# A change to a kernel

A Trainium2 kernel in Tile. Each change is traced through the code before it is run; then its result is given, and at the end why.

## The inputs

The reference program's inputs, by name, type and shape:

~~~text
x: float32 [1, 128, 512]
ctx_2048: float32 [1, 12544, 512]
L0_xattn_ln_w: float32 [512]
L0_xattn_ln_b: float32 [512]
L0_xattn_wq: float32 [2048, 512]
L0_xattn_wq_scale: float32 []
L0_xattn_q_in_scale: float32 [512]
L0_xattn_wqx: float32 [2048, 512]
L0_xattn_wqx_scale: float32 []
L0_xattn_qx_in_scale: float32 [512]
L0_xattn_wk: float32 [1024, 512]
L0_xattn_wk_scale: float32 []
L0_xattn_k_in_scale: float32 [512]
L0_xattn_wv: float32 [1024, 512]
L0_xattn_wv_scale: float32 []
L0_xattn_v_in_scale: float32 [512]
L0_xattn_w_kv_x: float32 [2048, 512]
L0_xattn_qln_w: float32 [128]
L0_xattn_qln_b: float32 [128]
L0_xattn_kln_w: float32 [128]
L0_xattn_kln_b: float32 [128]
L0_xattn_qxln_w: float32 [128]
L0_xattn_qxln_b: float32 [128]
L0_xattn_kxln_w: float32 [128]
L0_xattn_kxln_b: float32 [128]
L0_xattn_wproj: float32 [512, 4096]
L0_xattn_proj_w_scale: float32 []
L0_xattn_proj_in_scale: float32 []
L0_xattn_proj_smooth: float32 [4096]
L0_attn_ln_g: float32 [512]
L0_attn_ln_b: float32 [512]
L0_attn_Wq: float32 [512, 512]
L0_attn_bq: float32 [512]
L0_attn_Wk: float32 [512, 512]
L0_attn_bk: float32 [512]
L0_attn_Wv: float32 [512, 512]
L0_attn_bv: float32 [512]
L0_attn_Wo: float32 [512, 512]
L0_attn_bo: float32 [512]
L0_ffn_wg: float32 [32, 512]
L0_ffn_w1: float32 [32, 512, 192]
L0_ffn_v1: float32 [32, 512, 192]
L0_ffn_w2: float32 [32, 192, 512]
~~~

## The kernel

This version passes the check below. Parts that the changes do not touch are left out, as marked.

~~~python
import math
from contextlib import ExitStack
import concourse.bass as bass
import concourse.tile as tile
from concourse import mybir
from concourse.masks import make_identity
from concourse._compat import with_exitstack
F32 = mybir.dt.float32
BF16 = mybir.dt.bfloat16
U16 = mybir.dt.uint16
AF = mybir.ActivationFunctionType
ALU = mybir.AluOpType
AX = mybir.AxisListType
PSUM = bass.MemoryType.PSUM
P = 128
H = 512
NK = H // P
S = 128
T = 12544
NH, G, D = 16, 8, 128
CH = 512
E, F, FH = 32, 192, 96
AH, AD = 16, 32
EPS = 1e-5
FP8_MAX = 448.0
_COLS = {}
# ... lines 27 to 35 left out
NCOL = _n
_SCAL = ("wq", "wqx", "wk", "wv", "pw", "pin")
# ... lines 38 to 61 left out
):
    nc = tc.nc
    scale = 1.0 / math.sqrt(D)
    keep = ctx.enter_context(tc.tile_pool(name="keep", bufs=1))
    small = ctx.enter_context(tc.tile_pool(name="small", bufs=4))
    chunks = [(t0, min(CH, T - t0)) for t0 in range(0, T, CH)]
    NCH = len(chunks)
    HS = 2 * S
    x_sb = keep.tile([S, H], F32, name="x_sb")
    nc.sync.dma_start(out=x_sb, in_=x)
    colt = keep.tile([P, NCOL], F32, name="colt")
    nc.sync.dma_start(out=colt, in_=cols)
    sc = keep.tile([P, 6], F32, name="sc")
    nc.sync.dma_start(out=sc, in_=scal.partition_broadcast(P))
    def col(name, k=0):
        c0, _ = _COLS[name]
        return colt[:, c0 + k : c0 + k + 1]
    def scl(name):
        i = _SCAL.index(name)
        return sc[:, i : i + 1]
    ident = keep.tile([P, P], F32, name="ident")
    make_identity(nc, ident)
    mhalf = keep.tile([P, 8], F32, name="mhalf")
    nc.gpsimd.memset(mhalf, -0.5)
    ones = keep.tile([P, P], F32, name="ones")
    nc.gpsimd.memset(ones, 1.0)
    fold = keep.tile([P, 32], F32, name="fold")
    nc.vector.tensor_tensor(fold, ident[:, 0:32], ident[:, 32:64], ALU.add)
    nc.vector.tensor_tensor(fold, fold, ident[:, 64:96], ALU.add)
    nc.vector.tensor_tensor(fold, fold, ident[:, 96:128], ALU.add)
    nc.vector.tensor_scalar(fold, fold, 1.0 / D, None, ALU.mult)
    rcol = keep.tile([P, NCOL], F32, name="rcol")
    c0 = _COLS["q_in"][0]
    nc.vector.reciprocal(rcol[:, c0 : c0 + 16], colt[:, c0 : c0 + 16])
    c1 = _COLS["smooth"][0]
    nc.vector.reciprocal(rcol[:, c1 : c1 + 32], colt[:, c1 : c1 + 32])
    qxT = keep.tile([P, NH, S], F32, name="qxT")
    qb = keep.tile([S, NH], F32, name="qb")
    catq = keep.tile([P, NH, S], BF16, name="catq")
    def stream_of(pool, stream):
        loaded, taken = [], [0]
        def load_ahead():
            i = len(loaded)
            if i < len(stream):
                t = pool.tile([P, NK, H], F32, tag="w", name=f"w_{i}")
                nc.sync.dma_start(out=t, in_=stream[i])
                loaded.append(t)
        def next_w():
            t = loaded[taken[0]]
            taken[0] += 1
            return t
        return load_ahead, next_w
    def rstd(var, n, tag):
        v = small.tile([P, n], F32, tag=f"ve{tag}", name=f"ve{tag}")
        nc.gpsimd.tensor_scalar(v, var, EPS, None, ALU.add)
        r = small.tile([P, n], F32, tag=f"rs{tag}", name=f"rs{tag}")
        nc.gpsimd.tensor_tensor(r, v, mhalf[:, :n], ALU.pow)
        return r
    def norm_heads(dst, src):
        st = small.tile([P, 4, 6], F32, tag="st4", name="st4")
        mv = small.tile([P, 4, 2], F32, tag="mv4", name="mv4")
# ... lines 123 to 132 left out
    def norm_rows(dst, src):
        st = small.tile([P, 6], F32, tag="st1", name="st1")
        mv = small.tile([P, 2], F32, tag="mv1", name="mv1")
        nc.vector.bn_stats(st, src)
        nc.vector.bn_aggr(mv, st)
        rs = rstd(mv[:, 1:2], 1, "1")
        nc.vector.tensor_scalar(dst, src, mv[:, 0:1], rs, ALU.subtract, ALU.mult)
    def quantise(pool, dst, src, rname, k0):
        r0 = _COLS[rname][0] + k0
        t = pool.tile([P, 4, S], F32, tag="qz_t", name="qz_t")
        for k in range(4):
            nc.vector.tensor_scalar(
                t[:, k, :], src[:, k, :], rcol[:, r0 + k : r0 + k + 1], FP8_MAX,
                ALU.mult, ALU.min,
            )
        y = pool.tile([P, 4, S], BF16, tag="qz_y", name="qz_y")
        nc.vector.tensor_scalar(y, t, -FP8_MAX, None, ALU.max)
        e = pool.tile([P, 4, S], U16, tag="qz_e", name="qz_e")
        nc.vector.tensor_single_scalar(e, y.bitcast(U16), 0x7F80, ALU.bitwise_and)
        m = pool.tile([P, 4, S], F32, tag="qz_m", name="qz_m")
        nc.vector.tensor_scalar(m, e.bitcast(BF16), 2.0**-6, 1.5 * 2.0**20, ALU.max, ALU.mult)
        z = pool.tile([P, 4, S], F32, tag="qz_t", name="qz_z")
        nc.vector.tensor_tensor(z, y, m, ALU.add)
        nc.vector.tensor_tensor(dst, z, m, ALU.subtract)
    def transposed(pool, src):
        ps = pool.tile([P, 4, S], F32, tag="ps", name="ps_t")
        for k in range(4):
            nc.tensor.transpose(ps[:, k, :], src[:, k * P : (k + 1) * P], ident)
        return ps
    main = ExitStack()
    wkvp = main.enter_context(tc.tile_pool(name="wkvp", bufs=1))
    ctxp = main.enter_context(tc.tile_pool(name="ctxp", bufs=2))
    wkv = wkvp.tile([P, NK, 2 * G * D], F32, name="wkv")
    ctx_v = ctxT.rearrange("(k p) t -> p k t", p=P)
    ctx_tiles = {}
    def load_ctx(c):
        t0, n = chunks[c]
        t = ctxp.tile([P, NK, CH], F32, tag="ctx", name=f"ctx_{c}")
        nc.sync.dma_start(out=t[:, :, :n], in_=ctx_v[:, :, t0 : t0 + n])
        ctx_tiles[c] = t
    with tc.tile_pool(name="wst", bufs=4) as wst, tc.tile_pool(name="pre", bufs=2) as pre, tc.tile_pool(
        name="pre1", bufs=1
    ) as pre1, tc.tile_pool(name="pre_ps", bufs=6, space=PSUM) as pps:
        stream = []
        for src, n in ((wqxT, 4), (wkT, 2), (wvT, 2), (wqT, 4)):
            v = src.rearrange("(k p) o -> p k o", p=P)
            stream += [v[:, :, i * H : (i + 1) * H] for i in range(n)]
        load_ahead, next_w = stream_of(wst, stream)
        for _ in range(4):
            load_ahead()
        xn = pre.tile([S, H], F32, tag="xn", name="xn")
        norm_rows(xn, x_sb)
        xnn = pre.tile([S, H], F32, tag="xn", name="xnn")
        norm_rows(xnn, xn)
        ps = transposed(pps, xnn)
        lnT = pre1.tile([P, NK, S], F32, name="lnT")
        for k in range(NK):
            nc.vector.tensor_scalar(
                lnT[:, k, :], ps[:, k, :], col("ln_w", k), col("ln_b", k), ALU.mult, ALU.add
            )
        xq = {}
        for nm in ("qx_in", "k_in", "v_in", "q_in"):
            t = pre1.tile([P, NK, S], F32, name=f"x_{nm}")
# ... lines 196 to 199 left out
        def project(xs, w):
            ps = pps.tile([S, H], F32, tag="ps", name="ps_p")
            for k in range(NK):
                nc.tensor.matmul(ps, lhsT=xs[:, k, :], rhs=w[:, k, :], start=k == 0, stop=k == NK - 1)
            return ps
        def project_norm(xs, sname, wname, bname, dstT):
            ps = project(xs, next_w())
            load_ahead()
            t = pre.tile([S, H], F32, tag="pn", name="pn")
            nc.scalar.activation(t, ps, AF.Copy, scale=scl(sname))
            n = pre.tile([S, H], F32, tag="pnn", name="pnn")
            norm_heads(n, t)
            pt = transposed(pps, n)
            nc.scalar.activation(dstT, pt, AF.Identity, bias=col(bname), scale=col(wname))
        psb = pps.tile([S, NH], F32, tag="ps", name="ps_b")
        for i in range(4):
            qraw = pre.tile([P, 4, S], F32, tag="qT", name="qraw")
            project_norm(xq["qx_in"], "wqx", "qxln_w", "qxln_b", qraw)
            nc.vector.tensor_scalar(
                qxT[:, 4 * i : 4 * i + 4, :], qraw, col("kxln_w"), None, ALU.mult
            )
            for j in range(4):
                nc.tensor.matmul(
                    psb[:, 4 * i + j : 4 * i + j + 1], lhsT=qraw[:, j, :], rhs=col("kxln_b"),
                    start=True, stop=True,
                )
        nc.vector.tensor_copy(qb, psb)
        for k in range(NK):
            nc.sync.dma_start(out=wkv[:, k, :], in_=wkvT[k * P : (k + 1) * P, :])
        load_ctx(0)
        for k in range(NK):
            wk4 = wkv[:, k, : G * D].rearrange("p (g d) -> p g d", d=D)
            wm = small.tile([P, G], F32, tag="wm", name="wm")
            nc.vector.tensor_reduce(wm, wk4, AX.X, ALU.add)
            nc.vector.tensor_scalar(wm, wm, 1.0 / D, None, ALU.mult)
            nc.vector.tensor_tensor(
                wk4, wk4, wm[:, :, None].to_broadcast([P, G, D]), ALU.subtract
            )
        kT = pre1.tile([P, G, S], F32, name="kT")
        for i in range(2):
            project_norm(xq["k_in"], "wk", "kln_w", "kln_b", kT[:, 4 * i : 4 * i + 4, :])
        vv = pre1.tile([S, G * D], F32, name="vv")
        for i in range(2):
            ps = project(xq["v_in"], next_w())
            load_ahead()
            nc.scalar.activation(vv[:, i * H : (i + 1) * H], ps, AF.Copy, scale=scl("wv"))
        for i in range(4):
            qT = pre.tile([P, 4, S], F32, tag="qT", name="qT")
            project_norm(xq["q_in"], "wq", "qln_w", "qln_b", qT)
            pss = pps.tile([S, 4, S], F32, tag="ps", name="ps_s")
            for j in range(4):
                nc.tensor.matmul(
                    pss[:, j, :], lhsT=qT[:, j, :], rhs=kT[:, 2 * i + j // 2, :], start=True, stop=True
                )
            mx = small.tile([S, 4], F32, tag="mx", name="mx")
            nc.vector.tensor_reduce(mx, pss, AX.X, ALU.max)
            nb = small.tile([S, 4], F32, tag="nb4", name="nb4")
            nc.vector.tensor_scalar(nb, mx, -scale, None, ALU.mult)
            pe = pre.tile([S, 4, S], F32, tag="pe", name="pe")
            sm = small.tile([S, 4], F32, tag="sm", name="sm")
# ... lines 260 to 264 left out
            rl = small.tile([S, 4], F32, tag="rl4", name="rl4")
            nc.vector.reciprocal(rl, sm)
            for j in range(4):
                nc.vector.tensor_scalar(pe[:, j, :], pe[:, j, :], rl[:, j : j + 1], None, ALU.mult)
            pt = transposed(pps, pe.rearrange("p j t -> p (j t)"))
            peT = pre.tile([S, 4, S], F32, tag="peT", name="peT")
            nc.scalar.copy(peT, pt)
            po = pps.tile([P, 4, S], F32, tag="ps", name="ps_o")
            for a in range(2):
                g = 2 * i + a
                nc.tensor.matmul(
                    po[:, 2 * a : 2 * a + 2, :], lhsT=vv[:, g * D : (g + 1) * D],
                    rhs=peT[:, 2 * a : 2 * a + 2, :], start=True, stop=True,
                )
            quantise(pre, catq[:, 4 * i : 4 * i + 4, :], po, "smooth", 4 * i)
    ol = [keep.tile([P, 2, HS], F32, name=f"ol{g}") for g in range(G)]
    mB = [keep.tile([P, 2, HS], F32, name=f"mB{j}") for j in range(G // 2)]
    with main:
        kvp = main.enter_context(tc.tile_pool(name="kv", bufs=1))
        sp = main.enter_context(tc.tile_pool(name="sp", bufs=9))
        tmp = main.enter_context(tc.tile_pool(name="tmp", bufs=2))
        ps_kv = main.enter_context(tc.tile_pool(name="ps_kv", bufs=2, space=PSUM))
        ps_s = main.enter_context(tc.tile_pool(name="ps_s", bufs=2, space=PSUM))
        ps_o = main.enter_context(tc.tile_pool(name="ps_o", bufs=1, space=PSUM))
        ps_t = main.enter_context(tc.tile_pool(name="ps_t", bufs=3, space=PSUM))
        KT = kvp.tile([P, G, CH], F32, name="KT")
        V = kvp.tile([P, CH // P, G * D], F32, name="V")
        rstds, prob, alpha, mrun = {}, {}, {}, [None] * (G // 2)
        def k_unit(c, g):
            n = chunks[c][1]
            ps = ps_kv.tile([P, CH], F32, tag="kv", name="k_ps")
            for k in range(NK):
                nc.tensor.matmul(
                    ps[:, :n], lhsT=wkv[:, k, g * D : (g + 1) * D], rhs=ctx_tiles[c][:, k, :n],
                    start=k == 0, stop=k == NK - 1,
                )
            if g % 2:
                nc.vector.tensor_copy(KT[:, g, :n], ps[:, :n])
            else:
                nc.scalar.copy(KT[:, g, :n], ps[:, :n])
        def k_sums(c, j):
            n = chunks[c][1]
            sq = tmp.tile([P, 2, CH], F32, tag="sq", name="sq")
            nc.scalar.activation(sq[:, :, :n], KT[:, 2 * j : 2 * j + 2, :n], AF.Square)
            r = tmp.tile([P, 2, CH // 32], F32, tag="sqr", name="sqr")
            for i in range(2):
                nc.vector.tensor_reduce(
                    r[:, i, : n // 32], sq[:, i, :n].rearrange("p (b i) -> p b i", i=32),
                    AX.X, ALU.add, apply_transpose=True,
                )
            return r
        def k_rstd(c, j, r):
            nt = chunks[c][1] // P
            ps = ps_t.tile([P, 2, CH // P], F32, tag="t", name="v_ps")
            rv = r.rearrange("p g (t b) -> p g t b", b=4)
            for b in range(4):
                nc.tensor.matmul(
                    ps[32 * b : 32 * b + 32, :, :nt], lhsT=fold, rhs=rv[:, :, :nt, b],
                    start=True, stop=True,
                )
            ve = small.tile([P, 2, CH // P], F32, tag="kve", name="kve")
            nc.vector.tensor_scalar(ve[:, :, :nt], ps[:, :, :nt], EPS, None, ALU.add)
            rs = small.tile([P, 2, CH // P], F32, tag="krs", name="krs")
            nc.gpsimd.tensor_tensor(
                rs[:, :, :nt], ve[:, :, :nt],
                mhalf.rearrange("p (g t) -> p g t", g=2)[:, :, :nt], ALU.pow,
            )
            rstds[c, 2 * j], rstds[c, 2 * j + 1] = rs[:, 0, :], rs[:, 1, :]
        def v_unit(c, u):
            t, nb = u // 2, u % 2
            ps = ps_kv.tile([P, H], F32, tag="kv", name="v_ps")
            for k in range(NK):
                nc.tensor.matmul(
                    ps, lhsT=ctx_tiles[c][:, k, t * P : (t + 1) * P],
                    rhs=wkv[:, k, G * D + nb * H : G * D + (nb + 1) * H],
                    start=k == 0, stop=k == NK - 1,
                )
            if nb:
                nc.vector.tensor_copy(V[:, t, nb * H : (nb + 1) * H], ps)
            else:
                nc.scalar.copy(V[:, t, nb * H : (nb + 1) * H], ps)
        def scores(c, g):
            nt = chunks[c][1] // P
            s = sp.tile([P, CH // P, HS], F32, tag="s", name="s")
            rs = rstds.pop((c, g))
            for t0 in range(0, nt, 2):
                ps = ps_s.tile([P, 2, HS], F32, tag="s", name="s_ps")
                for t in range(t0, t0 + 2):
                    nc.tensor.matmul(
                        ps[:, t - t0, :], lhsT=KT[:, g, t * P : (t + 1) * P],
                        rhs=qxT[:, 2 * g : 2 * g + 2, :], start=True, stop=True,
                    )
                for t in range(t0, t0 + 2):
                    nc.scalar.activation(
                        s[:, t, :], ps[:, t - t0, :], AF.Copy, scale=rs[:, t : t + 1]
                    )
            mx = tmp.tile([P, HS], F32, tag="mx", name="mx", bufs=4)
            nc.vector.tensor_reduce(mx, s[:, :nt, :].rearrange("p t c -> p c t"), AX.X, ALU.max)
            prob[g] = s
            return mx
        def max_rows(c, j, mx):
            ps = ps_t.tile([S, 4, P], F32, tag="t", name="m_ps")
            for i in range(4):
                nc.tensor.transpose(ps[:, i, :], mx[i // 2][:, (i % 2) * S : (i % 2 + 1) * S], ident)
            b = qb[:, 4 * j : 4 * j + 4]
            m = small.tile([S, 4], F32, tag=f"m{j}", name="m_new", bufs=2)
# ... lines 371 to 375 left out
            sh = small.tile([S, 4], F32, tag="sh", name="sh")
            nc.vector.tensor_tensor(sh, m, b, ALU.subtract)
            return sh
        def spread(c, j, sh):
            nt = chunks[c][1] // P
            ps = ps_t.tile([P, 2, HS], F32, tag="t", name="b_ps")
            for i in range(4):
                nc.tensor.transpose(
                    ps[:, i // 2, (i % 2) * S : (i % 2 + 1) * S],
                    sh[:, i : i + 1].to_broadcast([S, P]), ident,
                )
            for a in range(2):
                s = prob[2 * j + a]
                nc.vector.tensor_tensor(
                    s[:, :nt, :], s[:, :nt, :], ps[:, a, None, :].to_broadcast([P, nt, HS]),
                    ALU.subtract,
                )
                nc.scalar.activation(s[:, :nt, :], s[:, :nt, :], AF.Exp, scale=scale)
            if c:
                al = tmp.tile([P, 2, HS], F32, tag="al", name="al", bufs=G // 2 + 1)
                nc.vector.tensor_tensor(al, mB[j], ps, ALU.subtract)
                nc.scalar.activation(al, al, AF.Exp, scale=scale)
                alpha[j] = al
            nc.scalar.copy(mB[j], ps)
        def outputs(c, g):
            nt = chunks[c][1] // P
            s = prob.pop(g)
            ps = ps_o.tile([D, HS], F32, tag="o", name="o_ps")
            for t in range(nt):
                nc.tensor.matmul(
                    ps, lhsT=V[:, t, g * D : (g + 1) * D], rhs=s[:, t, :],
                    start=t == 0, stop=t == nt - 1,
                )
            sums = s[:, :nt, :].rearrange("p t c -> p c t")
            if c:
                al = alpha[g // 2]
                nc.gpsimd.tensor_tensor(
                    ol[g], ol[g], al[:, g % 2, None, :].to_broadcast([P, 2, HS]), ALU.mult
                )
                ls = tmp.tile([P, HS], F32, tag="ls", name="ls")
                nc.vector.tensor_reduce(ls, sums, AX.X, ALU.add)
                nc.gpsimd.tensor_tensor(ol[g][:, 1, :], ol[g][:, 1, :], ls, ALU.add)
                nc.vector.tensor_tensor(ol[g][:, 0, :], ol[g][:, 0, :], ps, ALU.add)
            else:
                nc.vector.tensor_reduce(ol[g][:, 1, :], sums, AX.X, ALU.add)
                nc.vector.tensor_copy(ol[g][:, 0, :], ps)
        def keys(c, others):
            sums = {}
            for g in range(G):
                k_unit(c, g)
                if g % 2:
                    sums[g // 2] = k_sums(c, g // 2)
                if g in (4, 6):
                    k_rstd(c, g // 2 - 2, sums.pop(g // 2 - 2))
                if others:
                    others(g)
            for j in range(2, 4):
                k_rstd(c, j, sums.pop(j))
        keys(0, None)
        for c in range(NCH):
            if c + 1 < NCH:
                load_ctx(c + 1)
            nv = 2 * chunks[c][1] // P
            mx, sh = {}, {}
            def maxima(u):
                if u >= 2 and u % 2 == 0 and u <= G:
                    j = u // 2 - 1
                    sh[j] = max_rows(c, j, (mx.pop(2 * j), mx.pop(2 * j + 1)))
                if u >= 3 and u % 2 and u <= G + 1:
                    j = (u - 3) // 2
                    spread(c, j, sh.pop(j))
            for g in range(G):
                mx[g] = scores(c, g)
                if g < nv:
                    v_unit(c, g)
                maxima(g)
            def others(g):
                maxima(G + g)
                outputs(c, g)
            if c + 1 < NCH:
                keys(c + 1, others)
            else:
                for g in range(G):
                    others(g)
    NB = 6
    with tc.tile_pool(name="wst2", bufs=4, reuse_waits="tile") as wst, tc.tile_pool(
        name="moe", bufs=NB, reuse_waits="tile"
    ) as moe, tc.tile_pool(name="post", bufs=2) as post, tc.tile_pool(name="post1", bufs=1) as post1:
        v = wprojT.rearrange("(b k p) o -> b p k o", p=P, k=NK)
        stream = [v[i] for i in range(8)]
        stream += [w.rearrange("(k p) o -> p k o", p=P) for w in (aWq, aWk, aWv, aWo)]
        load_ahead, next_w = stream_of(wst, stream)
        for _ in range(4):
            load_ahead()
        mask = post1.tile([P, P], F32, name="mask")
        nc.gpsimd.memset(mask, 0.0)
        nc.gpsimd.affine_select(
            out=mask, in_=mask, compare_op=ALU.is_ge, fill=-1e30, base=0,
            pattern=[[-1, P]], channel_multiplier=1,
        )
        def load_expert(e):
            gu = moe.tile([P, NK, 2, F], F32, tag="gu", name=f"gu_{e}")
            nc.sync.dma_start(out=gu[:, :, 0, :], in_=w1[e].rearrange("(k p) f -> p k f", p=P))
            nc.sync.dma_start(out=gu[:, :, 1, :], in_=v1[e].rearrange("(k p) f -> p k f", p=P))
            dn = moe.tile([FH, 2, H], F32, tag="dn", name=f"dn_{e}")
            nc.sync.dma_start(out=dn, in_=w2[e].rearrange("(a p) o -> p a o", p=FH))
            return gu, dn
        experts = {e: load_expert(e) for e in range(NB)}
        bvo = post1.tile([P, 2, H], F32, name="bvo")
        nc.sync.dma_start(out=bvo, in_=rows.partition_broadcast(P))
        wg = post1.tile([P, NK, E], F32, name="wg")
        nc.sync.dma_start(out=wg, in_=wgT.rearrange("(k p) e -> p k e", p=P))
        with tc.tile_pool(name="po_ps", bufs=3, space=PSUM) as pps, tc.tile_pool(
            name="po_s", bufs=1, space=PSUM
        ) as pss:
            psx = pps.tile([S, H], F32, tag="acc", name="ps_proj", bufs=1)
            def proj(blk, src):
                w = next_w()
                for k in range(4):
                    i = 4 * blk + k
                    nc.tensor.matmul(psx, lhsT=src[:, k, :], rhs=w[:, k, :], start=i == 0, stop=i == 31)
                load_ahead()
            for b in range(4):
                cq = post.tile([P, 4, S], F32, tag="cq", name="cq")
                nc.vector.tensor_copy(cq, catq[:, 4 * b : 4 * b + 4, :])
                proj(b, cq)
            for b in range(4):
                o = post.tile([P, 4, S], F32, tag="o", name="o")
                pl = pps.tile([P, 4 * S], F32, tag="ps", name="ps_sum")
                for a in range(2):
                    nc.tensor.matmul(
                        pl[:, a * HS : (a + 1) * HS], lhsT=ones, rhs=ol[2 * b + a][:, 1, :],
                        start=True, stop=True,
                    )
                rl = post.tile([P, 4 * S], F32, tag="rl", name="rl")
                nc.vector.reciprocal(rl, pl)
                for a in range(2):
                    nc.vector.tensor_tensor(
                        o[:, 2 * a : 2 * a + 2, :].rearrange("p h s -> p (h s)"), ol[2 * b + a][:, 0, :],
                        rl[:, a * HS : (a + 1) * HS], ALU.mult,
                    )
                cq = post.tile([P, 4, S], F32, tag="cq", name="cq")
                quantise(post, cq, o, "smooth", 16 + 4 * b)
                proj(4 + b, cq)
            ps2 = small.tile([P, 1], F32, tag="ps2", name="ps2")
            nc.vector.tensor_tensor(ps2, scl("pin"), scl("pw"), ALU.mult)
            x1 = post1.tile([S, H], F32, name="x1")
            nc.vector.scalar_tensor_tensor(x1, psx, ps2, x_sb, ALU.mult, ALU.add)
            xn = post.tile([S, H], F32, tag="xn", name="xn1")
            norm_rows(xn, x1)
            xnn = post.tile([S, H], F32, tag="xn", name="xnn1")
            norm_rows(xnn, xn)
            pt = transposed(pps, xnn)
            xT = post1.tile([P, NK, S], F32, name="xT1")
            for k in range(NK):
                nc.vector.tensor_scalar(
                    xT[:, k, :], pt[:, k, :], col("g", k), col("b", k), ALU.mult, ALU.add
                )
            qkT = []
            for nm in ("bq", "bk"):
                w = next_w()
                ps = pps.tile([P, NK, S], F32, tag="ps", name="ps_qk")
# ... lines 538 to 543 left out
                t = post1.tile([P, NK, S], F32, name=f"T_{nm}")
# ... lines 545 to 548 left out
            ps = pps.tile([S, H], F32, tag="ps", name="ps_v")
            for k in range(NK):
                nc.tensor.matmul(ps, lhsT=xT[:, k, :], rhs=w[:, k, :], start=k == 0, stop=k == NK - 1)
            va = post1.tile([S, H], F32, name="va")
            nc.vector.tensor_tensor(va, ps, bvo[:, 0, :], ALU.add)
            sps = pss.tile([S, 4, 4, S], F32, name="sps")
# ... lines 555 to 560 left out
            pe = post1.tile([S, 4, 4, S], F32, name="pe1")
            mx = post1.tile([S, 4, 4], F32, name="mx1")
            sm = post1.tile([S, 4, 4], F32, name="sm1")
            rl = post1.tile([S, 4, 4], F32, name="rl1")
# ... lines 565 to 580 left out
            pav = pps.tile([P, 4, S], F32, tag="acc", name="ps_av", bufs=1)
            for a in range(4):
                pt = transposed(pps, pe[:, a].rearrange("p j t -> p (j t)"))
                peT = post.tile([S, 4, S], F32, tag="peT", name="peT1")
# ... lines 585 to 591 left out
            avT = post1.tile([P, 4, S], F32, name="avT")
            nc.vector.tensor_copy(avT, pav)
            w = next_w()
            ps = pps.tile([S, H], F32, tag="ps", name="ps_wo")
            for k in range(NK):
                nc.tensor.matmul(ps, lhsT=avT[:, k, :], rhs=w[:, k, :], start=k == 0, stop=k == NK - 1)
            x2 = post1.tile([S, H], F32, name="x2")
            nc.vector.tensor_tensor(x2, ps, bvo[:, 1, :], ALU.add)
            nc.vector.tensor_tensor(x2, x2, x1, ALU.add)
        with tc.tile_pool(name="mo_t", bufs=2, space=PSUM) as mps, tc.tile_pool(
            name="mo_g", bufs=3, space=PSUM
        ) as gps, tc.tile_pool(name="mo_o", bufs=1, space=PSUM) as ops:
            xn = post.tile([S, H], F32, tag="xn", name="xn2")
            norm_rows(xn, x2)
            pt = transposed(mps, xn)
            xT = post1.tile([P, NK, S], F32, name="xT2")
            nc.vector.tensor_copy(xT, pt)
            pl = gps.tile([S, E], F32, tag="gu", name="ps_l")
            for k in range(NK):
                nc.tensor.matmul(pl, lhsT=xT[:, k, :], rhs=wg[:, k, :], start=k == 0, stop=k == NK - 1)
            lg = post1.tile([S, E], F32, name="lg")
            nc.vector.tensor_copy(lg, pl)
            top = post1.tile([S, 8], F32, name="top")
            nc.vector.max(top, lg)
            rest = post1.tile([S, E], F32, name="rest")
            nc.vector.match_replace(rest, top, lg, -3.0e38)
            sel = post1.tile([S, E], F32, name="sel")
            nc.vector.tensor_tensor(sel, rest, lg, ALU.not_equal)
            nm = small.tile([S, 1], F32, tag="nm", name="nm")
            nc.vector.tensor_scalar(nm, top[:, 0:1], -1.0, None, ALU.mult)
            ex = post1.tile([S, E], F32, name="ex")
            nc.scalar.activation(ex, lg, AF.Exp, bias=nm)
            wt = post1.tile([S, E], F32, name="wt")
            nc.vector.tensor_tensor(wt, ex, sel, ALU.mult)
            ws = small.tile([S, 1], F32, tag="ws", name="ws")
            nc.vector.tensor_reduce(ws, wt, AX.X, ALU.add)
            rw = small.tile([S, 1], F32, tag="rw", name="rw")
            nc.vector.reciprocal(rw, ws)
            nc.vector.tensor_scalar(wt, wt, rw, None, ALU.mult)
            acc = ops.tile([S, H], F32, name="moe_acc")
            def up(e):
                gu, _ = experts[e]
                ps = gps.tile([S, 2, F], F32, tag="gu", name="gu_ps")
# ... lines 635 to 638 left out
                sg = post.tile([S, F], F32, tag="sg", name="sg")
                nc.scalar.activation(sg, ps[:, 0, :], AF.Sigmoid)
                hh = post.tile([S, F], F32, tag="hh", name="hh")
# ... lines 642 to 646 left out
            def down(e, hh):
                _, dn = experts.pop(e)
                pt = mps.tile([FH, 2, S], F32, tag="ps", name="h_ps")
                for a in range(2):
                    nc.tensor.transpose(pt[:, a, :], hh[:, a * FH : (a + 1) * FH], ident)
                hT = post.tile([FH, 2, S], F32, tag="hT", name="hT")
                nc.scalar.copy(hT, pt)
                for a in range(2):
                    nc.tensor.matmul(
                        acc, lhsT=hT[:, a, :], rhs=dn[:, a, :],
                        start=e == 0 and a == 0, stop=e == E - 1 and a == 1,
                    )
# ... lines 659 to 665 left out
            y = post1.tile([S, H], F32, name="y")
            nc.vector.tensor_tensor(y, acc, x2, ALU.add)
            nc.sync.dma_start(out=out, in_=y)
def kernel(**inputs):
# ... lines 670 to 676 left out
    def by_partition(v):
        return v.reshape(-1, P).T
# ... lines 679 to 701 left out
    args = [
        nc.dram_tensor(k, v.shape, mybir.dt.from_np(v.dtype), kind="ExternalInput").ap()
        for k, v in arrays.items()
    ]
    args.append(nc.dram_tensor("out_0", (S, H), F32, kind="ExternalOutput").ap())
# ... lines 707 to 711 left out
~~~

## The check

Each version is built for the chip and then run in the instruction-level simulator with its race detector on. The run must end, and the outputs must be finite and agree with the reference within bounds. A version can fail by a data race, a semaphore race, a deadlock, NaN or inf, wrong values, a read of memory that it has not written, or a refusal by the build. The simulator fills memory that was never written with NaN and refuses most reads of bytes that still belong to an earlier tile. Tile gives a tile its slot at its first write; tiles of one tag take their slots in the order in which the code first writes them, while other ready work may be reordered; a deadlock over slots is found when the kernel is built. The race detector takes semaphore waits and drains, with what follows from them, as order. Queue order serves between TensorE's matmuls and transposes, except in the row-tile case below; on another engine it does not order a compute instruction's write after an earlier compute instruction's read, whatever the distance. It also counts as data races, when nothing orders them, two engines on one PSUM bank and 32-partition quadrant, reads included; two matmuls from different row tiles of one tiling mode into one bank and quadrant; and two Pool instructions in which different Q7 cores both read or both write the same 16 partitions, the cores being counted from each operand's start partition. A wait on an engine's compute instruction covers its earlier compute instructions. Most reads of SBUF or PSUM bytes last written under another tensor's name are refused, padding included.

## Change 1, to the kernel above

~~~diff
--- before.py
+++ after.py
@@ -67,8 +67,6 @@
     chunks = [(t0, min(CH, T - t0)) for t0 in range(0, T, CH)]
     NCH = len(chunks)
     HS = 2 * S
-    x_sb = keep.tile([S, H], F32, name="x_sb")
-    nc.sync.dma_start(out=x_sb, in_=x)
     colt = keep.tile([P, NCOL], F32, name="colt")
     nc.sync.dma_start(out=colt, in_=cols)
     sc = keep.tile([P, 6], F32, name="sc")
@@ -79,6 +77,8 @@
     def scl(name):
         i = _SCAL.index(name)
         return sc[:, i : i + 1]
+    x1c = keep.tile([S, H], F32, name="x1c")
+    nc.sync.dma_start(out=x1c, in_=x)
     ident = keep.tile([P, P], F32, name="ident")
     make_identity(nc, ident)
     mhalf = keep.tile([P, 8], F32, name="mhalf")
@@ -97,7 +97,9 @@
     nc.vector.reciprocal(rcol[:, c1 : c1 + 32], colt[:, c1 : c1 + 32])
     qxT = keep.tile([P, NH, S], F32, name="qxT")
     qb = keep.tile([S, NH], F32, name="qb")
-    catq = keep.tile([P, NH, S], BF16, name="catq")
+    ps2 = keep.tile([P, 1], F32, name="ps2")
+    nc.vector.tensor_tensor(ps2, sc[:, _SCAL.index("pin") : _SCAL.index("pin") + 1],
+                            sc[:, _SCAL.index("pw") : _SCAL.index("pw") + 1], ALU.mult)
     def stream_of(pool, stream):
         loaded, taken = [], [0]
         def load_ahead():
@@ -162,7 +164,8 @@
     main = ExitStack()
     wkvp = main.enter_context(tc.tile_pool(name="wkvp", bufs=1))
     ctxp = main.enter_context(tc.tile_pool(name="ctxp", bufs=2))
-    wkv = wkvp.tile([P, NK, 2 * G * D], F32, name="wkv")
+    wkv = wkvp.tile([P, NK, 2, 2 * H], F32, name="wkv")
+    wsum = [wkvp.tile([P, 2, 2 * H], F32, name=f"wsum{i}") for i in range(3)]
     ctx_v = ctxT.rearrange("(k p) t -> p k t", p=P)
     ctx_tiles = {}
     def load_ctx(c):
@@ -170,18 +173,45 @@
         t = ctxp.tile([P, NK, CH], F32, tag="ctx", name=f"ctx_{c}")
         nc.sync.dma_start(out=t[:, :, :n], in_=ctx_v[:, :, t0 : t0 + n])
         ctx_tiles[c] = t
-    with tc.tile_pool(name="wst", bufs=4) as wst, tc.tile_pool(name="pre", bufs=2) as pre, tc.tile_pool(
+    def mix_tokens(c):
+        h = chunks[c][1] // 2
+        t = ctx_tiles[c]
+        b11, b12 = t[:, 0:2, 0:h], t[:, 0:2, h : 2 * h]
+        b21, b22 = t[:, 2:4, 0:h], t[:, 2:4, h : 2 * h]
+        m = [
+            ctxp.tile([P, 2, CH // 2], F32, tag=f"mix{i}", name=f"mix{i}_{c}")[:, :, :h]
+            for i in range(3)
+        ]
+        t1, t2, t4 = m
+        nc.gpsimd.tensor_tensor(t1, b12, b11, ALU.subtract)
+        nc.gpsimd.tensor_tensor(t2, b22, t1, ALU.subtract)
+        nc.gpsimd.tensor_tensor(b12, b22, b12, ALU.subtract)
+        nc.gpsimd.tensor_tensor(t4, b21, t2, ALU.subtract)
+        mixed[c] = (b11, b21, b22, t4, t1, t2, b12)
+    mixed = {}
+    aw = [[wkv[:, 0:2, o, :], wkv[:, 2:4, o, :]] for o in range(2)]
+    mixed_w = (aw[0][0], aw[0][1], wsum[2], aw[1][1], wsum[0], wsum[1], aw[1][0])
+    def mix_weights():
+        s1, s2, s4 = wsum
+        nc.gpsimd.tensor_tensor(s1, aw[1][0], aw[1][1], ALU.add)
+        nc.gpsimd.tensor_tensor(s2, s1, aw[0][0], ALU.subtract)
+        nc.gpsimd.tensor_tensor(aw[1][0], aw[0][0], aw[1][0], ALU.subtract)
+        nc.gpsimd.tensor_tensor(s4, aw[0][1], s2, ALU.subtract)
+    with tc.tile_pool(name="wst", bufs=3) as wst, tc.tile_pool(name="pre", bufs=2) as pre, tc.tile_pool(
         name="pre1", bufs=1
     ) as pre1, tc.tile_pool(name="pre_ps", bufs=6, space=PSUM) as pps:
         stream = []
         for src, n in ((wqxT, 4), (wkT, 2), (wvT, 2), (wqT, 4)):
             v = src.rearrange("(k p) o -> p k o", p=P)
             stream += [v[:, :, i * H : (i + 1) * H] for i in range(n)]
+        v = wprojT.rearrange("(b k p) o -> b p k o", p=P, k=NK)
+        for i in range(4):
+            stream.insert(len(stream) - 3 + i, v[i])
         load_ahead, next_w = stream_of(wst, stream)
-        for _ in range(4):
+        for _ in range(3):
             load_ahead()
         xn = pre.tile([S, H], F32, tag="xn", name="xn")
-        norm_rows(xn, x_sb)
+        norm_rows(xn, x1c)
         xnn = pre.tile([S, H], F32, tag="xn", name="xnn")
         norm_rows(xnn, xn)
         ps = transposed(pps, xnn)
@@ -225,16 +255,27 @@
                 )
         nc.vector.tensor_copy(qb, psb)
         for k in range(NK):
-            nc.sync.dma_start(out=wkv[:, k, :], in_=wkvT[k * P : (k + 1) * P, :])
+            src = wkvT[k * P : (k + 1) * P, :]
+            src_k = src[:, : G * D].rearrange("p (u h o) -> p u h o", u=2, h=2)
+            for h in range(2):
+                nc.sync.dma_start(
+                    out=wkv[:, k, h, :H].rearrange("p (u o) -> p u o", u=2), in_=src_k[:, :, h, :]
+                )
+            nc.sync.dma_start(
+                out=wkv[:, k, :, H:], in_=src[:, G * D :].rearrange("p (h o) -> p h o", h=2)
+            )
         load_ctx(0)
         for k in range(NK):
-            wk4 = wkv[:, k, : G * D].rearrange("p (g d) -> p g d", d=D)
-            wm = small.tile([P, G], F32, tag="wm", name="wm")
-            nc.vector.tensor_reduce(wm, wk4, AX.X, ALU.add)
-            nc.vector.tensor_scalar(wm, wm, 1.0 / D, None, ALU.mult)
-            nc.vector.tensor_tensor(
-                wk4, wk4, wm[:, :, None].to_broadcast([P, G, D]), ALU.subtract
-            )
+            for h in range(2):
+                wk4 = wkv[:, k, h, :H].rearrange("p (g d) -> p g d", d=D)
+                wm = small.tile([P, 4], F32, tag="wm", name="wm")
+                nc.vector.tensor_reduce(wm, wk4, AX.X, ALU.add)
+                nc.vector.tensor_scalar(wm, wm, 1.0 / D, None, ALU.mult)
+                nc.vector.tensor_tensor(
+                    wk4, wk4, wm[:, :, None].to_broadcast([P, 4, D]), ALU.subtract
+                )
+        mix_weights()
+        mix_tokens(0)
         kT = pre1.tile([P, G, S], F32, name="kT")
         for i in range(2):
             project_norm(xq["k_in"], "wk", "kln_w", "kln_b", kT[:, 4 * i : 4 * i + 4, :])
@@ -243,6 +284,7 @@
             ps = project(xq["v_in"], next_w())
             load_ahead()
             nc.scalar.activation(vv[:, i * H : (i + 1) * H], ps, AF.Copy, scale=scl("wv"))
+        psx = pps.tile([S, H], F32, tag="acc", name="ps_core", bufs=1)
         for i in range(4):
             qT = pre.tile([P, 4, S], F32, tag="qT", name="qT")
             project_norm(xq["q_in"], "wq", "qln_w", "qln_b", qT)
@@ -276,35 +318,84 @@
                     po[:, 2 * a : 2 * a + 2, :], lhsT=vv[:, g * D : (g + 1) * D],
                     rhs=peT[:, 2 * a : 2 * a + 2, :], start=True, stop=True,
                 )
-            quantise(pre, catq[:, 4 * i : 4 * i + 4, :], po, "smooth", 4 * i)
+            cq = pre.tile([P, 4, S], F32, tag="cq", name="cq")
+            quantise(pre, cq, po, "smooth", 4 * i)
+            w = next_w()
+            for k in range(4):
+                nc.tensor.matmul(
+                    psx, lhsT=cq[:, k, :], rhs=w[:, k, :], start=i + k == 0, stop=i + k == 6
+                )
+            load_ahead()
+        nc.vector.scalar_tensor_tensor(x1c, psx, ps2, x1c, ALU.mult, ALU.add)
     ol = [keep.tile([P, 2, HS], F32, name=f"ol{g}") for g in range(G)]
     mB = [keep.tile([P, 2, HS], F32, name=f"mB{j}") for j in range(G // 2)]
     with main:
         kvp = main.enter_context(tc.tile_pool(name="kv", bufs=1))
-        sp = main.enter_context(tc.tile_pool(name="sp", bufs=9))
+        sp = main.enter_context(tc.tile_pool(name="sp", bufs=8))
         tmp = main.enter_context(tc.tile_pool(name="tmp", bufs=2))
-        ps_kv = main.enter_context(tc.tile_pool(name="ps_kv", bufs=2, space=PSUM))
-        ps_s = main.enter_context(tc.tile_pool(name="ps_s", bufs=2, space=PSUM))
-        ps_o = main.enter_context(tc.tile_pool(name="ps_o", bufs=1, space=PSUM))
-        ps_t = main.enter_context(tc.tile_pool(name="ps_t", bufs=3, space=PSUM))
+        ps_kv = main.enter_context(tc.tile_pool(name="ps_kv", bufs=3, space=PSUM))
+        ps_so = main.enter_context(tc.tile_pool(name="ps_so", bufs=3, space=PSUM))
+        ps_t = main.enter_context(tc.tile_pool(name="ps_t", bufs=2, space=PSUM))
         KT = kvp.tile([P, G, CH], F32, name="KT")
         V = kvp.tile([P, CH // P, G * D], F32, name="V")
         rstds, prob, alpha, mrun = {}, {}, {}, [None] * (G // 2)
-        def k_unit(c, g):
-            n = chunks[c][1]
-            ps = ps_kv.tile([P, CH], F32, tag="kv", name="k_ps")
-            for k in range(NK):
-                nc.tensor.matmul(
-                    ps[:, :n], lhsT=wkv[:, k, g * D : (g + 1) * D], rhs=ctx_tiles[c][:, k, :n],
-                    start=k == 0, stop=k == NK - 1,
-                )
-            if g % 2:
-                nc.vector.tensor_copy(KT[:, g, :n], ps[:, :n])
-            else:
-                nc.scalar.copy(KT[:, g, :n], ps[:, :n])
+        def unit(mm, view, d11, d12, d21, d22):
+            a = ps_kv.tile([P, CH], F32, tag="kv", name="a_ps")
+            b = ps_kv.tile([P, CH], F32, tag="kv", name="b_ps2")
+            c = ps_kv.tile([P, CH], F32, tag="kv", name="c_ps")
+            va, vb, vc = view(a), view(b), view(c)
+            def held(name):
+                t = tmp.tile([P, CH], F32, tag="u", name=name, bufs=3)
+                nc.scalar.copy(view(t), va)
+                return view(t)
+            mm(a, 0, True)
+            p1 = held("p1")
+            mm(b, 1, True)
+            nc.vector.tensor_tensor(d11, vb, p1, ALU.add)
+            yield
+            mm(a, 5, False)
+            u2 = held("u2")
+            mm(c, 4, True)
+            yield
+            mm(a, 6, False)
+            u3 = held("u3")
+            nc.vector.tensor_tensor(d22, vc, u3, ALU.add)
+            yield
+            mm(a, 3, False)
+            nc.scalar.copy(d21, va)
+            mm(c, 2, False)
+            nc.vector.tensor_tensor(d12, vc, u2, ALU.add)
+            yield
+        def k_unit(c, u):
+            h = chunks[c][1] // 2
+            def mm(ps, i, first):
+                w, x = mixed_w[i], mixed[c][i]
+                for j in range(2):
+                    for k in range(2):
+                        nc.tensor.matmul(
+                            ps[:, j * h : (j + 1) * h],
+                            lhsT=w[:, k, (2 * u + j) * D : (2 * u + j + 1) * D], rhs=x[:, k, :],
+                            start=first and j == k == 0, stop=j == k == 1, skip_group_check=True,
+                        )
+            o1, o2 = KT[:, 4 * u : 4 * u + 2, :], KT[:, 4 * u + 2 : 4 * u + 4, :]
+            return unit(
+                mm, lambda t: t[:, : 2 * h].rearrange("p (g t) -> p g t", g=2),
+                o1[:, :, 0:h], o1[:, :, h : 2 * h], o2[:, :, 0:h], o2[:, :, h : 2 * h],
+            )
+        def v_unit(c, v):
+            nt = chunks[c][1] // P
+            def mm(ps, i, first):
+                w, x = mixed_w[i], mixed[c][i]
+                for k in range(2):
+                    nc.tensor.matmul(
+                        ps, lhsT=x[:, k, v * P : (v + 1) * P], rhs=w[:, k, H : 2 * H],
+                        start=first and k == 0, stop=k == 1, skip_group_check=True,
+                    )
+            t1, t2 = V[:, v, :], V[:, nt // 2 + v, :]
+            return unit(mm, lambda t: t, t1[:, :H], t2[:, :H], t1[:, H:], t2[:, H:])
         def k_sums(c, j):
             n = chunks[c][1]
-            sq = tmp.tile([P, 2, CH], F32, tag="sq", name="sq")
+            sq = tmp.tile([P, 2, CH], F32, tag="sq", name="sq", bufs=1)
             nc.scalar.activation(sq[:, :, :n], KT[:, 2 * j : 2 * j + 2, :n], AF.Square)
             r = tmp.tile([P, 2, CH // 32], F32, tag="sqr", name="sqr")
             for i in range(2):
@@ -330,25 +421,12 @@
                 mhalf.rearrange("p (g t) -> p g t", g=2)[:, :, :nt], ALU.pow,
             )
             rstds[c, 2 * j], rstds[c, 2 * j + 1] = rs[:, 0, :], rs[:, 1, :]
-        def v_unit(c, u):
-            t, nb = u // 2, u % 2
-            ps = ps_kv.tile([P, H], F32, tag="kv", name="v_ps")
-            for k in range(NK):
-                nc.tensor.matmul(
-                    ps, lhsT=ctx_tiles[c][:, k, t * P : (t + 1) * P],
-                    rhs=wkv[:, k, G * D + nb * H : G * D + (nb + 1) * H],
-                    start=k == 0, stop=k == NK - 1,
-                )
-            if nb:
-                nc.vector.tensor_copy(V[:, t, nb * H : (nb + 1) * H], ps)
-            else:
-                nc.scalar.copy(V[:, t, nb * H : (nb + 1) * H], ps)
         def scores(c, g):
             nt = chunks[c][1] // P
             s = sp.tile([P, CH // P, HS], F32, tag="s", name="s")
             rs = rstds.pop((c, g))
             for t0 in range(0, nt, 2):
-                ps = ps_s.tile([P, 2, HS], F32, tag="s", name="s_ps")
+                ps = ps_so.tile([P, 2, HS], F32, tag="s", name="s_ps")
                 for t in range(t0, t0 + 2):
                     nc.tensor.matmul(
                         ps[:, t - t0, :], lhsT=KT[:, g, t * P : (t + 1) * P],
@@ -358,7 +436,7 @@
                     nc.scalar.activation(
                         s[:, t, :], ps[:, t - t0, :], AF.Copy, scale=rs[:, t : t + 1]
                     )
-            mx = tmp.tile([P, HS], F32, tag="mx", name="mx", bufs=4)
+            mx = tmp.tile([P, HS], F32, tag="mx", name="mx", bufs=3)
             nc.vector.tensor_reduce(mx, s[:, :nt, :].rearrange("p t c -> p c t"), AX.X, ALU.max)
             prob[g] = s
             return mx
@@ -384,58 +462,62 @@
                     ps[:, i // 2, (i % 2) * S : (i % 2 + 1) * S],
                     sh[:, i : i + 1].to_broadcast([S, P]), ident,
                 )
+            if c:
+                al = tmp.tile([P, 2, HS], F32, tag="al", name="al", bufs=3)
+                nc.vector.tensor_tensor(al, mB[j], ps, ALU.subtract)
+                nc.scalar.activation(al, al, AF.Exp, scale=scale)
             for a in range(2):
-                s = prob[2 * j + a]
+                g = 2 * j + a
+                s = prob[g]
                 nc.vector.tensor_tensor(
                     s[:, :nt, :], s[:, :nt, :], ps[:, a, None, :].to_broadcast([P, nt, HS]),
                     ALU.subtract,
                 )
                 nc.scalar.activation(s[:, :nt, :], s[:, :nt, :], AF.Exp, scale=scale)
-            if c:
-                al = tmp.tile([P, 2, HS], F32, tag="al", name="al", bufs=G // 2 + 1)
-                nc.vector.tensor_tensor(al, mB[j], ps, ALU.subtract)
-                nc.scalar.activation(al, al, AF.Exp, scale=scale)
-                alpha[j] = al
+                if c:
+                    nc.gpsimd.tensor_tensor(
+                        ol[g], ol[g], al[:, a, None, :].to_broadcast([P, 2, HS]), ALU.mult
+                    )
+                    first = ol[g][:, 1, :]
+                else:
+                    first = s[:, 0, :]
+                for t in range(0 if c else 1, nt):
+                    nc.gpsimd.tensor_tensor(ol[g][:, 1, :], first, s[:, t, :], ALU.add)
+                    first = ol[g][:, 1, :]
             nc.scalar.copy(mB[j], ps)
         def outputs(c, g):
             nt = chunks[c][1] // P
             s = prob.pop(g)
-            ps = ps_o.tile([D, HS], F32, tag="o", name="o_ps")
+            ps = ps_so.tile([D, HS], F32, tag="s", name="o_ps")
             for t in range(nt):
                 nc.tensor.matmul(
                     ps, lhsT=V[:, t, g * D : (g + 1) * D], rhs=s[:, t, :],
                     start=t == 0, stop=t == nt - 1,
                 )
-            sums = s[:, :nt, :].rearrange("p t c -> p c t")
             if c:
-                al = alpha[g // 2]
-                nc.gpsimd.tensor_tensor(
-                    ol[g], ol[g], al[:, g % 2, None, :].to_broadcast([P, 2, HS]), ALU.mult
-                )
-                ls = tmp.tile([P, HS], F32, tag="ls", name="ls")
-                nc.vector.tensor_reduce(ls, sums, AX.X, ALU.add)
-                nc.gpsimd.tensor_tensor(ol[g][:, 1, :], ol[g][:, 1, :], ls, ALU.add)
                 nc.vector.tensor_tensor(ol[g][:, 0, :], ol[g][:, 0, :], ps, ALU.add)
             else:
-                nc.vector.tensor_reduce(ol[g][:, 1, :], sums, AX.X, ALU.add)
                 nc.vector.tensor_copy(ol[g][:, 0, :], ps)
+        def parts(units):
+            for u in units:
+                yield from u
         def keys(c, others):
             sums = {}
-            for g in range(G):
-                k_unit(c, g)
-                if g % 2:
-                    sums[g // 2] = k_sums(c, g // 2)
-                if g in (4, 6):
-                    k_rstd(c, g // 2 - 2, sums.pop(g // 2 - 2))
+            todo = parts(k_unit(c, u) for u in range(2))
+            for i in range(8):
+                next(todo)
+                if i % 4 == 3:
+                    for j in (i // 2 - 1, i // 2):
+                        sums[j] = k_sums(c, j)
                 if others:
-                    others(g)
-            for j in range(2, 4):
-                k_rstd(c, j, sums.pop(j))
-        keys(0, None)
+                    others(i)
+                if i in (5, 6):
+                    k_rstd(c, i - 5, sums.pop(i - 5))
+            return sums
+        sums = keys(0, None)
         for c in range(NCH):
             if c + 1 < NCH:
                 load_ctx(c + 1)
-            nv = 2 * chunks[c][1] // P
             mx, sh = {}, {}
             def maxima(u):
                 if u >= 2 and u % 2 == 0 and u <= G:
@@ -444,16 +526,20 @@
                 if u >= 3 and u % 2 and u <= G + 1:
                     j = (u - 3) // 2
                     spread(c, j, sh.pop(j))
+            todo = parts(v_unit(c, v) for v in range(chunks[c][1] // HS))
             for g in range(G):
                 mx[g] = scores(c, g)
-                if g < nv:
-                    v_unit(c, g)
+                next(todo, None)
                 maxima(g)
+                if g in (0, 1):
+                    k_rstd(c, g + 2, sums.pop(g + 2))
+                if g == 2 and c + 1 < NCH:
+                    mix_tokens(c + 1)
             def others(g):
                 maxima(G + g)
                 outputs(c, g)
             if c + 1 < NCH:
-                keys(c + 1, others)
+                sums = keys(c + 1, others)
             else:
                 for g in range(G):
                     others(g)
@@ -462,7 +548,7 @@
         name="moe", bufs=NB, reuse_waits="tile"
     ) as moe, tc.tile_pool(name="post", bufs=2) as post, tc.tile_pool(name="post1", bufs=1) as post1:
         v = wprojT.rearrange("(b k p) o -> b p k o", p=P, k=NK)
-        stream = [v[i] for i in range(8)]
+        stream = [v[i] for i in range(4, 8)]
         stream += [w.rearrange("(k p) o -> p k o", p=P) for w in (aWq, aWk, aWv, aWo)]
         load_ahead, next_w = stream_of(wst, stream)
         for _ in range(4):
@@ -493,12 +579,8 @@
                 w = next_w()
                 for k in range(4):
                     i = 4 * blk + k
-                    nc.tensor.matmul(psx, lhsT=src[:, k, :], rhs=w[:, k, :], start=i == 0, stop=i == 31)
+                    nc.tensor.matmul(psx, lhsT=src[:, k, :], rhs=w[:, k, :], start=i == 0, stop=i == 15)
                 load_ahead()
-            for b in range(4):
-                cq = post.tile([P, 4, S], F32, tag="cq", name="cq")
-                nc.vector.tensor_copy(cq, catq[:, 4 * b : 4 * b + 4, :])
-                proj(b, cq)
             for b in range(4):
                 o = post.tile([P, 4, S], F32, tag="o", name="o")
                 pl = pps.tile([P, 4 * S], F32, tag="ps", name="ps_sum")
@@ -516,11 +598,9 @@
                     )
                 cq = post.tile([P, 4, S], F32, tag="cq", name="cq")
                 quantise(post, cq, o, "smooth", 16 + 4 * b)
-                proj(4 + b, cq)
-            ps2 = small.tile([P, 1], F32, tag="ps2", name="ps2")
-            nc.vector.tensor_tensor(ps2, scl("pin"), scl("pw"), ALU.mult)
+                proj(b, cq)
             x1 = post1.tile([S, H], F32, name="x1")
-            nc.vector.scalar_tensor_tensor(x1, psx, ps2, x_sb, ALU.mult, ALU.add)
+            nc.vector.scalar_tensor_tensor(x1, psx, ps2, x1c, ALU.mult, ALU.add)
             xn = post.tile([S, H], F32, tag="xn", name="xn1")
             norm_rows(xn, x1)
             xnn = post.tile([S, H], F32, tag="xn", name="xnn1")
~~~

### Trace

**Step 1. Hunks in order.**
- `x_sb` becomes `x1c` in `keep`. The new `ps2` [P,1] joins `keep` and `catq` leaves.
- `wkv` becomes [P,4,2,1024], and three `wsum` tiles [P,2,1024] are added.
- `mix_tokens` and `mix_weights` are new on Pool, with tags `mix0..2` in `ctxp`.
- `wst` goes from 4 to 3 slots, and four `wprojT` blocks are inserted in the stream.
- The `wkvT` load is permuted and the mean subtraction runs per half.
- `psx` (tag `acc`) accumulates in the first phase, then updates `x1c`.
- PSUM pools become `ps_kv` 3, `ps_so` 3, `ps_t` 2. `sp` becomes 8, and the `sq`, `mx` and `al` slots shrink.
- `unit` is a generator that `k_unit` and `v_unit` use. The rescale and row sums of `ol` move into `spread`.
- `keys` returns `sums`, so two `k_rstd` calls move into the next loop. The last phase projects four blocks only.

**Step 2. Early tiles.** `x1c` is loaded by DMA before `norm_rows(xn, x1c)`. `ps2` reads columns of `sc`, which its broadcast DMA writes. The later in-place `scalar_tensor_tensor(x1c, psx, ps2, x1c, ...)` has one PSUM tensor and one SBUF tensor, which VectorE may take. The final `x1` uses the same `ps2` and the updated `x1c`, so both halves of the projection are scaled once and x is added once.

**Step 3. Does the weight stream keep its order?** Length 12 gives an insert at 9: wq0 is at 8, v0 at 9, wq1 at 10. Length 13 gives 13-3+1=11, between wq1 and wq2. Length 14 gives 13, between wq2 and wq3. Length 15 gives 15, an append. The consumers are 4+2+2 projections and then alternating `project_norm` and `next_w()`, 16 in all. Three loads run ahead, and each `load_ahead()` follows the matmuls that read the slot it reuses. No slot cycle arises.

**Step 4. `psx` flags.** `i + k == 0` holds only at i=0,k=0 and `i + k == 6` only at i=3,k=3. The bank is its own, 6+1=7 of 8, so transposes elsewhere cannot clear its bits. In the last phase i = 0..15 with `stop=i == 15`, and the stream is `v[4..7]`. The blocks match. `cq` is now fp32 straight from `quantise`, and values cut to fp8 precision lose nothing by skipping bf16.

**Step 5. Weight layout.** `wkv[:, k, h, u*256+o]` receives K column u*512+h*256+o, that is head 4u+2h+o//128. The DMA shapes are [128,2,256] on both sides. The V part puts column h*512+o at `wkv[:, k, h, 512+o]`, with [128,2,512] on both sides. `wk4` splits 512 columns into 4 heads, and the mean is removed before `mix_weights()`.

**Step 6. Is the seven-product algebra right?** Write A for weights and B for tokens.
- `s1`=A21+A22, `s2`=s1-A11, A21 becomes A11-A21, `s4`=A12-s2.
- `t1`=B12-B11, `t2`=B22-t1, B12 becomes B22-B12, `t4`=B21-t2.
- Bank a starts as A11·B11, copied to `p1`. Bank b is A12·B21, so d11 is their sum, C11.
- a += s2·t2 gives `u2`, and c = s1·t1. a += (A11-A21)(B22-B12) gives `u3`, so d22 = c+u3 = C22.
- a += A22·t4, where t4 carries the opposite sign of the usual term, gives C21 by addition.
- c += s4·B22, so d12 = c+u2 = C12.

Both index tuples agree with these numbers. Each overwrite of A21 and B12 comes after its other reader in code: `s1` and `t1` respectively.

**Step 7. Accumulation bits.** In `k_unit`, only j=0,k=0 starts. The Trainium skill's PSUM page says that start clears the whole bank's bits for the written quadrants, so columns h..2h at j=1,k=0 overwrite and k=1 adds. Later calls with `first` False add on both halves. ScalarE reads between them change no bits, and the page allows a synchronised mid-group read. The left half never receives `stop`, but the last flag has no effect on hardware and `skip_group_check=True` is given. Tile orders each copy against the next matmul on that bank.

**Step 8. Destinations.** For u=1, o1 is heads 4,5 and o2 heads 6,7. Lhs columns (2u+j)*128 select heads 4u+j or 4u+2+j, as needed. V uses token tiles v and nt//2+v: 0/2, then 1/3. The last chunk has n=256 and h=128: tiles 0 and 1, one unit. `next(todo, None)` covers exhaustion. `keys` takes exactly 8 parts. All lines of a unit run before its fourth `yield`.

**Step 9. Sums and rstd.** At i=3, heads 0-3 are complete and j is 0,1. At i=7, j is 2,3. `sqr` has two slots: r0 and r1 are read at i=5,6, before r2 and r3 are written at 7. j=2,3 are read at g=0,1 of the next loop, and `scores(c, 4)` pops its rstd later. The `krs` count of four suffices.

**Step 10. Could a shrunken tag deadlock?**
- `mx`, 3 slots: mx0-2 live at g=2, then `max_rows(0)` frees two. mx4 at g=4 finds mx2, mx3 live. It fits.
- `sp`, 8 slots: g=7 takes the eighth, and the next chunk starts after all eight `outputs`.
- `al` dies inside `spread`. `u` holds at most u2, u3 and one more.
- `kv`: a, b, c fill three banks; the next a takes b's, free since part one, and the next b and c come after the unit ends.
- `ps_t` tiles die within their call. PSUM adds to 8 banks.
- `mix` slots of chunk c are last read by v parts of c and rewritten at g=2 of c+1.

**Step 11. The moved rescale.** `outputs(c-1, g)` all run before `spread(c, j)`, so the old sum is complete before the multiply, and `outputs(c, g)` adds after it. `al` reads `mB[j]` before `scalar.copy(mB[j], ps)`. At c=0 the sum starts from `s[:, 0, :]` plus t=1, writing row 1 before reading it. With nt=2 at the end, t=0,1 are added. All Pool operands are in SBUF and start at partition 0, so cores do not cross.

**Step 12. SBUF bytes.** `keep`: with about 80 columns inferred for NCOL, 36768. `small` about 2944. `wkvp` 32768+24576=57344. `ctxp` 16384+12288=28672. Main phase: `kv` 32768, `sp` 32768, `tmp` 4096+256+3072+6144+6144=19712. The total is 210976 against about 208 KiB. First phase: 125728 + `wst` 24576 + `pre` 2×20480 + `pre1` 18432 = 209696. Both fit, the first by about 2 KB. NCOL and parts of `norm_heads` and `max_rows` are left out, so this is narrow but not contradicted.

**Step 13. Weighing.** No printed line yields a fault. The riskiest new access is the in-place B12/A21 overwrite feeding product 6, closed by `t1` and `s1` being issued earlier on tracked tiles. Reuse of bank a across four products is closed by the single start per bank. The remaining doubts are the space margin and the group flags of the left half. A pass is expected.

Verdict before the run: it passes the check (chance of passing: 83 in 100).

### Result

The version passed the check. It also gave the right result on a Trainium2 chip.

## Why change 1 passed

A near version was refused by the build:

~~~text
ValueError: Not enough space for pool "pre1" with 18 kb per partition, max_allocated=0 in MemoryType.SB. There was 13.0625 kb per partition left
  Pool allocated at kernel.py:200
  line 787, in kernel: block_kernel(tc, *args)
~~~

From that version to this one:

~~~diff
--- before.py
+++ after.py
@@ -198,5 +198,5 @@
         nc.gpsimd.tensor_tensor(aw[1][0], aw[0][0], aw[1][0], ALU.subtract)
         nc.gpsimd.tensor_tensor(s4, aw[0][1], s2, ALU.subtract)
-    with tc.tile_pool(name="wst", bufs=4) as wst, tc.tile_pool(name="pre", bufs=2) as pre, tc.tile_pool(
+    with tc.tile_pool(name="wst", bufs=3) as wst, tc.tile_pool(name="pre", bufs=2) as pre, tc.tile_pool(
         name="pre1", bufs=1
     ) as pre1, tc.tile_pool(name="pre_ps", bufs=6, space=PSUM) as pps:
@@ -209,5 +209,5 @@
             stream.insert(len(stream) - 3 + i, v[i])
         load_ahead, next_w = stream_of(wst, stream)
-        for _ in range(4):
+        for _ in range(3):
             load_ahead()
         xn = pre.tile([S, H], F32, tag="xn", name="xn")
@@ -257,8 +257,9 @@
         for k in range(NK):
             src = wkvT[k * P : (k + 1) * P, :]
-            nc.sync.dma_start(
-                out=wkv[:, k, :, :H].rearrange("p h (u o) -> p u h o", u=2),
-                in_=src[:, : G * D].rearrange("p (u h o) -> p u h o", u=2, h=2),
-            )
+            src_k = src[:, : G * D].rearrange("p (u h o) -> p u h o", u=2, h=2)
+            for h in range(2):
+                nc.sync.dma_start(
+                    out=wkv[:, k, h, :H].rearrange("p (u o) -> p u o", u=2), in_=src_k[:, :, h, :]
+                )
             nc.sync.dma_start(
                 out=wkv[:, k, :, H:], in_=src[:, G * D :].rearrange("p (h o) -> p h o", h=2)
~~~

The limit that the near version broke is the first phase's SBUF. By step 12's totals the main phase has less room still, about 1,900 bytes against about 3,100. The change adds three `wsum` tiles of 8192 bytes and the `mix` tags (2048 × 3 × 2 = 12288 bytes), and both are still allocated when `pre1` opens. `bufs=3` on `wst` pays for this: one slot is 4 × 512 × 4 = 8192 bytes, 8 KiB.

The near version had `bufs=4`. The message says 13.0625 kb were left for an 18 kb `pre1`. Giving back one slot makes 21.0625, so 3.0625 kb, 3136 bytes, remain. The rule, from the message, is that a pool must fit in what is left per partition. The third hunk's DMA split moves no pool bytes, and the message does not concern it.

`for _ in range(3)` matches the slot count. A fourth load issued before any `next_w()` would have needed a slot still in use (not run with three slots).

The values hold because `mixed_w` and `mixed[c]` pair the seven products correctly. In-place `b12` and `aw[1][0]` are overwritten after `t1` and `s1` read them. One `start` per bank lets the second half overwrite on clear bits, as the Trainium skill's PSUM page states. The simulator and the chip both gave the right result.

The trace in hindsight. Step 12 decided it. Its sizes recount: `pre` 20480 × 2, `pre1` 18432, first phase 209696, main phase 210976 against about 208 KiB. It rested on an inferred NCOL and on left-out parts of `norm_heads` and `max_rows`. The message implies 3136 bytes free in the first phase, which with the step's total of 209696 makes about 212,800 usable. Step 10's slot for the next `a` is a guess, but nothing depends on which bank it takes. Steps 3, 6, 7 and 9 recount correctly. The result settles the space margin, the missing `stop` on the left half, and the shrunken `mx`, `al`, `sp` and PSUM counts.

To carry over. When a change adds long-lived SBUF tiles ahead of a phase's own pools, total every pool open together in each phase in bytes. When a streaming pool loses a slot to make room, check that its prefetch count falls with it.
